# A change to a kernel

A Trainium2 kernel in Tile. Each change is traced through the code before it is run; then its result is given, and at the end why.

## The inputs

From the reference program:

~~~python
kernel_name = 'mk_seq_preln_d2_jaxref_r4_9938b0'
~~~

The reference program's inputs, by name, type and shape:

~~~text
L0_attn_x: float32 [4, 1024, 256]
L0_attn_W_qkv: float32 [256, 768]
L0_attn_W_out: float32 [256, 256]
L0_ffn_gate_w: float32 [256, 8]
L0_ffn_gate_b: float32 [8]
L0_ffn_rw1: float32 [8, 256, 512]
L0_ffn_rb1: float32 [8, 512]
L0_ffn_rw2: float32 [8, 256, 512]
L0_ffn_rb2: float32 [8, 512]
L0_ffn_rw3: float32 [8, 512, 256]
L0_ffn_rb3: float32 [8, 256]
L0_ffn_sw1: float32 [2, 256, 512]
L0_ffn_sb1: float32 [2, 512]
L0_ffn_sw2: float32 [2, 256, 512]
L0_ffn_sb2: float32 [2, 512]
L0_ffn_sw3: float32 [2, 512, 256]
L0_ffn_sb3: float32 [2, 256]
L1_attn_wq: float32 [256, 256]
L1_attn_bq: float32 [256]
L1_attn_wk: float32 [256, 256]
L1_attn_bk: float32 [256]
L1_attn_wv: float32 [256, 256]
L1_attn_bv: float32 [256]
L1_attn_wo: float32 [256, 256]
L1_attn_bo: float32 [256]
L1_attn_gamma: float32 [256]
L1_attn_beta: float32 [256]
L1_ffn_gate_w: float32 [256, 8]
L1_ffn_experts: float32 [8, 256, 256]
~~~

## The kernel

This version passes the check below. Parts that the changes do not touch are left out, as marked.

~~~python
from contextlib import ExitStack
import concourse.bass as bass
import concourse.tile as tile
from concourse import mybir
from concourse._compat import with_exitstack
from concourse.masks import make_identity
F32 = mybir.dt.float32
F32R = mybir.dt.float32r
BF16 = mybir.dt.bfloat16
I32 = mybir.dt.int32
U32 = mybir.dt.uint32
AF = mybir.ActivationFunctionType
ALU = mybir.AluOpType
AX = mybir.AxisListType
PSUM = bass.MemoryType.PSUM
P = 128
D = 256
NB = 4
S = 1024
NT = NB * S // P
UT = 4
UN = UT * P
NU = NT // UT
H = 16
DH = 16
WIN = 64
E = 8
FF = 512
NF = FF // P
CAP = S // E
RB_LOG = 8
RB = 1 << RB_LOG
RBLOCKS = 2 * NT * P // RB + E - 1
EPS = 1e-5
CLIP = 1e-6
NEG = -1e30
# ... lines 37 to 70 left out
):
    nc = tc.nc
    mm = nc.tensor.matmul
    const = ctx.enter_context(tc.tile_pool(name="const", bufs=1))
    small = ctx.enter_context(tc.tile_pool(name="small", bufs=3))
    env = {}
    def open_psum(stack, **tags):
        env["ps"] = {
            tag: (stack.enter_context(tc.tile_pool(name=f"ps_{tag}", bufs=bufs, space=PSUM, reuse_waits="tile")), banks)
            for tag, (banks, bufs) in tags.items()
        }
    def psum(tag):
        pool, banks = env["ps"][tag]
        return pool.tile([P, 512 * banks], F32, tag=tag, name=f"ps_{tag}")
    def two_banks():
        return psum("two")
    def y_bank():
        return psum("y")
    def one_bank():
        return psum("one")
# ... lines 91 to 93 left out
    for i in range(NT):
        xt = const.tile([P, D], F32, tag=f"x{i}", name=f"x{i}")
        nc.sync.dma_start(out=xt, in_=x_rows[i * P : (i + 1) * P, :])
        x_t.append(xt)
    ident = const.tile([P, P], F32, tag="ident", name="ident")
    make_identity(nc, ident)
    identb = const.tile([P, P], BF16, tag="identb", name="identb")
    make_identity(nc, identb)
    eps_t = const.tile([P, 1], F32, tag="eps", name="eps_t")
    nc.vector.memset(eps_t, EPS)
    Q_PARTS = (0, 0, 0, 1, 1, 2)
    K_PARTS = (0, 1, 2, 0, 1, 0)
    def inverse_root(dst, var):
        n = var.shape[1]
        def tiny(name, dtype=F32):
            return small.tile([P, n], dtype, tag=f"{name}{n}", name=name)
# ... lines 110 to 118 left out
    def statistics(tiles):
        n = len(tiles)
        mv = small.tile([P, n, 2], F32, tag="mvn", name="mvn")
        for j, t in enumerate(tiles):
            st = small.tile([P, 6], F32, tag="st", name="st")
            nc.vector.bn_stats(st, t)
            nc.vector.bn_aggr(mv[:, j, :], st)
        rstd = small.tile([P, n], F32, tag="rstdn", name="rstdn")
        inverse_root(rstd, mv[:, :, 1])
        return mv, rstd
    def transposed(tiles):
        tp = one_bank()
        for jj in range(2):
            for kc in range(2):
                nc.tensor.transpose(
                    tp[:, kc * D + jj * P : kc * D + (jj + 1) * P],
                    tiles[jj][:, kc * P : (kc + 1) * P],
                    ident,
                )
        return tp.rearrange("p (k t) -> p k t", k=2)
    def split_transposed(tiles, pool, bufs=None):
        n = len(tiles) * P
        xh = pool.tile([P, 2, n], F32R, tag="xh", name="xh", bufs=bufs)
        xl = pool.tile([P, 2, n], F32R, tag="xl", name="xl", bufs=bufs)
        for j2 in range(len(tiles) // 2):
            split_pair(xh, xl, j2, tiles)
        return xh, xl
    def split_pair(xh, xl, j2, tiles):
        src = transposed(tiles[2 * j2 : 2 * j2 + 2])
        hi = xh[:, :, j2 * D : (j2 + 1) * D]
        nc.scalar.copy(hi, src)
        nc.vector.tensor_tensor(xl[:, :, j2 * D : (j2 + 1) * D], src, hi.bitcast(F32), ALU.subtract)
    def mm3(dst, lhs, rhs, lcols, rcols, first=True, last=True):
        n = 0
        for kc in range(2):
            for a, b in ((0, 0), (0, 1), (1, 0)):
                mm(
                    dst,
                    lhsT=lhs[a][:, kc, lcols],
                    rhs=rhs[b][:, kc, rcols],
                    start=(first and n == 0),
                    stop=(last and n == 5),
                )
                n += 1
    def three_parts(dst, src, bias=None):
        left = env["p"].tile([P, 512], F32, tag="left3", name="left3", bufs=2)
        if bias is None:
            nc.scalar.copy(dst[:, 0], src)
            nc.vector.tensor_tensor(left, src, dst[:, 0], ALU.subtract)
        else:
            nc.scalar.activation(dst[:, 0], src, AF.Identity, bias=bias)
            nc.vector.scalar_tensor_tensor(left, src, bias, dst[:, 0], ALU.add, ALU.subtract)
        nc.scalar.copy(dst[:, 1], left)
        nc.gpsimd.tensor_tensor(dst[:, 2], left, dst[:, 1], ALU.subtract)
    def bf16_parts(dst, src):
        left = small.tile([P, src.shape[1]], F32, tag="left", name="left")[: src.shape[0]]
        nc.vector.tensor_copy(dst[:, 0], src)
        nc.vector.tensor_tensor(left, src, dst[:, 0], ALU.subtract)
        nc.vector.tensor_copy(dst[:, 1], left)
        nc.vector.tensor_tensor(dst[:, 2], left, dst[:, 1], ALU.subtract)
    def head_rows(pool, w, name):
        t = pool.tile([P, 2, D], F32, name=name)
        for r in range(4):
            nc.scalar.dma_start(
                out=t[32 * r : 32 * r + 32],
                in_=w.rearrange("(r g x) e -> r x g e", r=4, g=2)[r],
            )
        return t
    def scale_shift(dst, lo, hi):
        n = hi - lo
        mv = small.tile([P, n, 2], F32, tag=f"mv{n}", name="mv")
        for j in range(n):
            st = small.tile([P, 6], F32, tag="st", name="st")
            nc.vector.bn_stats(st, x_t[lo + j])
            nc.vector.bn_aggr(mv[:, j, :], st)
        inverse_root(dst[:, 0, lo:hi], mv[:, :, 1])
        nc.vector.scalar_tensor_tensor(
            dst[:, 1, lo:hi], mv[:, :, 0], -1.0, dst[:, 0, lo:hi], ALU.mult, ALU.mult
        )
    def normal(dst, i, st):
        nc.scalar.activation(
            dst, x_t[i], AF.Identity, bias=st[:, 1, i : i + 1], scale=st[:, 0, i : i + 1]
        )
    def normalised_context(oT):
        q = env["p"].tile([P, 2, 2, 2, 2, 32], F32, tag="oq", name="oq", bufs=2)
        nc.vector.transpose(q.rearrange("p a g s b c -> p (a g s b c)"), oT)
        rec = small.tile([P, 16, 1], F32, tag="recn", name="recn")
        flat = q.rearrange("p a g s b c -> p (a g s b) c")
        nc.vector.reciprocal(rec, flat[:, :, DH : DH + 1])
        o = env["p"].tile([P, 2, 2, 2, 2, DH], F32, tag="on", name="on", bufs=2)
# ... lines 209 to 216 left out
        cT = env["p"].tile([P, 2, P], F32, tag="cTn", name="cTn", bufs=2)
# ... lines 218 to 221 left out
    dram0 = ctx.enter_context(tc.tile_pool(name="d0", bufs=1, space=bass.MemoryType.DRAM))
    x_rout = dram0.tile([RBLOCKS * RB, D], F32, name="x_rout")
    y_rout = dram0.tile([RBLOCKS * RB, D], F32, name="y_rout")
    pick_row = const.tile([P, 2, NT], I32, tag="pick_row", name="pick_row")
    pick_gate = const.tile([P, 2, NT], F32, tag="pick_gate", name="pick_gate")
    stat_f = const.tile([P, 2, NT], F32, tag="stat_f", name="stat_f")
    lg = const.tile([P, NT, E], F32, tag="lg", name="lg")
    with ExitStack() as lc:
        wpool = lc.enter_context(tc.tile_pool(name="a0_w", bufs=1))
        pool = env["p"] = lc.enter_context(tc.tile_pool(name="a0", bufs=2))
        dram = lc.enter_context(tc.tile_pool(name="a0_d", bufs=2, space=bass.MemoryType.DRAM))
        open_psum(lc, two=(2, 2), one=(1, 4))
        VT = 2
        VN = VT * P
        NV = NT // VT
        w_hi = wpool.tile([P, 2, 3 * D], F32R, name="w_hi")
        w_lo = wpool.tile([P, 2, 3 * D], F32R, name="w_lo")
        for m in range(3):
            cols = slice(m * D, (m + 1) * D)
            raw = pool.tile([P, 2, D], F32, tag="xh", name="raw")
# ... lines 242 to 248 left out
        gw = wpool.tile([P, 2, E], F32, name="gw")
        nc.scalar.dma_start(out=gw, in_=gate0_w.rearrange("(k p) e -> p k e", p=P))
        gb = wpool.tile([P, 1, E], F32, name="gb")
        nc.gpsimd.dma_start(out=gb[:, 0], in_=gate0_b.partition_broadcast(P))
        mask_q, mask_k = [], []
        for first in range(2):
            mq = wpool.tile([P, 2, 192], BF16, name=f"mask_q{first}")
# ... lines 256 to 264 left out
            mk = wpool.tile([P, 8, WIN], BF16, name=f"mask_k{first}")
# ... lines 266 to 280 left out
        for n in range(4):
            q_st.append(wpool.tile([P, H, VN], BF16, name=f"q0_st{n}"))
            kt = wpool.tile([P, H, WIN + VN], BF16, name=f"k0_st{n}")
            nc.gpsimd.memset(kt[96:], -1.0)
            k_st.append(kt)
            vt = wpool.tile([P, 2 * VT, H, 32], F32, name=f"v0_st{n}")
            nc.gpsimd.memset(vt.rearrange("p w h c -> p (w h) c")[:, :, DH:], 1.0)
            v_st.append(vt)
        zeros = wpool.tile([P, 1, D], F32, name="zeros")
        nc.gpsimd.memset(zeros, 0.0)
        ZB = RBLOCKS * RB // P // 6
        stat0 = wpool.tile([P, 2, NT], F32, name="stat0")
        def clear_rows(n: int):
            nc.sync.dma_start(
                out=x_rout[n * ZB * P : (n + 1) * ZB * P].rearrange("(j p) d -> p j d", p=P),
                in_=zeros.to_broadcast([P, ZB, D]),
            )
        def begins(u: int) -> bool:
            return u % (S // VN) == 0
        def prepare(u: int):
            n = u % 4
            if u % 4 == 0:
                scale_shift(stat0, VT * u, VT * (u + 4))
                yield
            if begins(u):
                nc.gpsimd.memset(k_st[n][:96, :, :WIN], 0.0)
                nc.gpsimd.memset(v_st[n][:WIN, 0, :, :DH], 0.0)
            else:
                nc.gpsimd.tensor_scalar(
                    k_st[n][:96, :, :WIN], k_st[(u - 1) % 4][:96, :, VN:], 1.0, 0.0, ALU.mult, ALU.add
                )
            tiles = []
            for j in range(VT):
                xn = pool.tile([P, D], F32, tag="xnu", name="xnu", bufs=2 * VT)
                normal(xn, VT * u + j, stat0)
                tiles.append(xn)
            yield
            xh, xl = split_transposed(tiles, pool)
            yield
            pss, all_parts = [], []
            for m in range(2):
                ps = one_bank()
                for h2 in range(2):
                    lo = m * D + h2 * P
                    mm3(ps[:, h2 * VN : (h2 + 1) * VN], w0, (xh, xl), slice(lo, lo + P), slice(0, VN))
                pss.append(ps)
                yield
                parts = pool.tile([P, 3, 2, VN], BF16, tag="parts", name="parts")
                three_parts(parts.rearrange("p i h t -> p i (h t)"), ps)
                all_parts.append(parts)
            vt = v_st[n]
            ps = one_bank()
            for j in range(VT):
                mm3(ps[:, j * D : (j + 1) * D], (xh, xl), w0, slice(j * P, (j + 1) * P), slice(2 * D, 3 * D))
            yield
            for j in range(VT):
                nc.scalar.copy(
                    vt[:, 2 * j + 1, :, :DH],
                    ps[:, j * D : (j + 1) * D].rearrange("p (h d) -> p h d", h=H),
                )
            for m, parts_of in enumerate((Q_PARTS, K_PARTS)):
                scratch = dram.tile([3, D, VN], BF16, tag=f"qk{m}", name=f"qk{m}")
                nc.sync.dma_start(
                    out=scratch.rearrange("i (h p) t -> p (i h) t", h=2),
                    in_=all_parts[m].rearrange("p i h t -> p (i h) t"),
                )
                dst = q_st[n] if m == 0 else k_st[n][:, :, WIN:]
                for blk, i in enumerate(parts_of):
                    nc.sync.dma_start(
                        out=dst[DH * blk : DH * blk + DH],
                        in_=scratch[i].rearrange("(c d) t -> d c t", d=DH),
                    )
                yield
            for j in range(VT):
                if j > 0 or not begins(u):
                    src = vt[WIN:, 2 * j - 1] if j else v_st[(u - 1) % 4][WIN:, 2 * VT - 1]
                    nc.sync.dma_start(out=vt[:WIN, 2 * j], in_=src)
                nc.sync.dma_start(out=vt[WIN:, 2 * j], in_=vt[:WIN, 2 * j + 1])
        tops = {}
        def maxima(u: int, j: int, n: int):
            q, k = q_st[u % 4], k_st[u % 4]
            if n == 0:
                tops[u, j] = small.tile([P, H], F32, tag="tops", name="tops")
            sc = two_banks()
            for b in range(2):
                dst = sc[:, b * 512 : b * 512 + 384]
                for s in range(2):
                    h = 4 * n + 2 * b + s
                    mm(
                        dst[:, s * 192 : (s + 1) * 192],
                        lhsT=q[:96, h, j * P : (j + 1) * P],
                        rhs=k[:96, h, j * P : j * P + 192],
                        start=(s == 0), stop=False, skip_group_check=True,
                    )
                mm(
                    dst, lhsT=identb, rhs=mask_q[int(begins(u) and j == 0)],
                    start=False, stop=True, skip_group_check=True,
                )
            nc.vector.tensor_reduce(
                tops[u, j][:, 4 * n : 4 * n + 4],
                sc.rearrange("p (b c) -> p b c", b=2)[:, :, :384].rearrange("p b (s k) -> p b s k", s=2),
                AX.X,
                ALU.max,
            )
            if n == 3:
                streams.append(top_rows(u, j))
        def top_rows(u: int, j: int):
            q = q_st[u % 4]
            mp = small.tile([P, 3, H], BF16, tag="mp", name="mp")
            bf16_parts(mp, tops.pop((u, j)))
            yield
            ps = env["ps"]["one"][0].tile([3 * H, P], BF16, tag="one", name="mT_ps")
            nc.tensor.transpose(ps, mp.rearrange("p i h -> p (i h)"), identb)
            mT = small.tile([3 * H, P], BF16, tag="mT", name="mT")
            nc.scalar.copy(mT, ps)
            yield
            scratch = dram.tile([3, H, P], BF16, tag="m_d", name="m_d", bufs=4)
            nc.gpsimd.dma_start(out=scratch.rearrange("i h t -> (i h) t"), in_=mT)
            nc.gpsimd.dma_start(out=q[96:99, :, j * P : (j + 1) * P], in_=scratch)
        held = {}
        def weights(u: int, j: int, w: int):
# ... lines 402 to 418 left out
            pt = pool.tile([P, H, WIN], F32, tag="pT", name="pT", bufs=3)
            nc.scalar.activation(pt.rearrange("p h q -> p (h q)"), sc, AF.Exp)
            return pt
        def sums(u: int, j: int, pts):
            oT = one_bank()
            for w in range(2):
# ... lines 425 to 444 left out
        def gate(u: int):
# ... lines 446 to 449 left out
            for j in range(VT):
                xn = pool.tile([P, D], F32, tag="xnu", name="xnu", bufs=2 * VT)
# ... lines 452 to 454 left out
            xT = pool.tile([P, 2, VN], F32, tag="left3", name="xT")
# ... lines 456 to 474 left out
        streams = []
        def step():
            for s in list(streams):
                if next(s, streams) is streams:
                    streams.remove(s)
# ... lines 480 to 497 left out
    with ExitStack() as lc:
        wpool = lc.enter_context(tc.tile_pool(name="f0_w", bufs=1))
        epool = lc.enter_context(tc.tile_pool(name="f0_e", bufs=2))
        pool = lc.enter_context(tc.tile_pool(name="f0", bufs=2))
        NE = E + 2
        open_psum(lc, two=(2, 2), one=(1, 2), y=(1, 2))
        def split(raw, hi, lo, engines=("vector", "vector"), scale=None):
            if scale is not None:
                nc.scalar.mul(raw, raw, scale)
            if engines[0] == "gpsimd":
                nc.gpsimd.tensor_scalar(hi, raw, 1.0, 0.0, ALU.mult, ALU.add)
            elif engines[0] == "scalar":
                nc.scalar.copy(hi, raw)
            else:
                nc.vector.tensor_copy(hi, raw)
            getattr(nc, engines[1]).tensor_tensor(lo, raw, hi.bitcast(F32), ALU.subtract)
        def load_expert(w1, w2, w3, engines, scale=None):
            parts = []
            for n, w in enumerate((w1, w2, w3)):
                shape = [P, 2, FF] if n < 2 else [P, NF, D]
                raw = epool.tile(shape, F32, tag=f"raw{n}", name="raw", bufs=1)
                nc.sync.dma_start(out=raw, in_=w)
                hi = epool.tile(shape, F32R, tag=f"hi{n}", name="hi")
                lo = epool.tile(shape, F32R, tag=f"lo{n}", name="lo")
                split(raw, hi, lo, engines[n], scale if n == 2 else None)
                parts.append((hi, lo))
            return parts
# ... lines 525 to 536 left out
        gp = gc.enter_context(tc.tile_pool(name="f0_g", bufs=1))
        b3_raw = gp.tile([3 * NE, D], F32, name="b3_raw")
# ... lines 539 to 541 left out
        b3 = wpool.tile([3 * NE, D], F32R, name="b3")
        b3_lo = gp.tile([3 * NE, D], F32, name="b3_lo")
# ... lines 544 to 547 left out
        bT = wpool.tile([P, NE, 2, NF], F32, name="bT")
        for n, (rb, sb) in enumerate(((rb1, sb1), (rb2, sb2))):
            b_raw = gp.tile([NE, FF], F32, tag="b_raw", name="b_raw")
# ... lines 551 to 561 left out
        bT_d = dram0.tile([E, P, 2 * NF], F32, name="bT_d")
# ... lines 563 to 566 left out
        def t3(name, dtype=F32):
            return gp.tile([P, NT, E], dtype, name=name)
        def t2(name):
            return gp.tile([P, NT, 1], F32, name=name)
        def wide(a):
            return a.to_broadcast([P, NT, E])
        down_i = wpool.tile([P, E], I32, name="down_i")
        nc.gpsimd.iota(down_i, pattern=[[-1, E]], base=E, channel_multiplier=0)
        down = wpool.tile([P, 1, E], F32, name="down")
        v.tensor_copy(down[:, 0, :], down_i)
        before = wpool.tile([P, P], BF16, name="before")
# ... lines 578 to 582 left out
        ones_b = wpool.tile([P, P], BF16, name="ones_b")
        nc.gpsimd.memset(ones_b, 1.0)
        block_i = wpool.tile([P, RBLOCKS], I32, name="block_i")
        nc.gpsimd.iota(block_i, pattern=[[1, RBLOCKS]], base=0, channel_multiplier=0)
        block = wpool.tile([P, RBLOCKS, 1], F32, name="block")
# ... lines 588 to 628 left out
        step = 1
# ... lines 630 to 635 left out
        blocks_i = gp.tile([P, 1, E], I32, name="blocks_i")
        cnt = gp.tile([P, 1, E], F32, name="cnt")
# ... lines 638 to 640 left out
        ends = [gp.tile([P, 1, E], F32, name=f"ends{n}") for n in range(2)]
        v.tensor_copy(ends[0], blocks_i)
        first = gp.tile([P, 1, E], F32, name="first")
        v.tensor_scalar(first, ends[0], -1.0, None, ALU.mult)
        a, b = ends
        step = 1
# ... lines 647 to 652 left out
        first_row = gp.tile([P, 1, E], F32, name="first_row")
        v.tensor_scalar(first_row, first, float(RB), None, ALU.mult)
        v.tensor_tensor(row, row, first_row.to_broadcast([P, NT, E]), ALU.add)
        rows_f = gp.tile([P, 2, NT], F32, name="rows_f")
# ... lines 657 to 662 left out
        cmp = gp.tile([P, RBLOCKS, E], F32, name="cmp")
# ... lines 664 to 669 left out
        of_f = gp.tile([P, RBLOCKS], F32, name="of_f")
        v.tensor_reduce(of_f, cmp, AX.X, ALU.add)
        v.tensor_scalar(of_f, of_f, -1.0, None, ALU.add)
        block_of = wpool.tile([P, RBLOCKS], I32, name="block_of")
        v.tensor_copy(block_of, of_f)
        share = gp.tile([P, NT, NE], F32, name="share")
        nc.gpsimd.memset(share, 0.5)
        v.tensor_tensor(share[:, :, :E], both, pr, ALU.mult)
        sh = wpool.tile([P, NT, 3 * NE], F32R, name="sh")
# ... lines 679 to 682 left out
        spool = lc.enter_context(tc.tile_pool(name="f0_s", bufs=2))
        def hidden(w, x, bias, f, n, hi_engine):
            ps = two_banks()
            for m in range(2):
                mm3(ps[:, m * n : (m + 1) * n], w[m], x, slice(f * P, (f + 1) * P), slice(0, n))
            act = spool.tile([P, n], F32, tag="act", name="act")
            nc.scalar.activation(act, ps[:, :n], AF.Silu, bias=bias[:, 0, f : f + 1])
            glu = spool.tile([P, n], F32, tag="glu", name="glu")
            v.scalar_tensor_tensor(glu, ps[:, n : 2 * n], bias[:, 1, f : f + 1], act, ALU.add, ALU.mult)
            gh = spool.tile([P, n], F32R, tag=f"gh{n}", name="gh", bufs=3 * UN // n)
            gl = spool.tile([P, n], F32R, tag=f"gl{n}", name="gl", bufs=3 * UN // n)
            split(glu, gh, gl, (hi_engine, "vector"))
            return gh, gl
        no_rows = wpool.tile([1, 512], BF16, name="no_rows")
        nc.gpsimd.memset(no_rows, 0.0)
        def half(banks, j):
            return banks[j // 2][:, (j % 2) * D : (j % 2 + 1) * D]
        def outward(dst, g, w3, f, j, first, last):
            for t, (a, b) in enumerate(((0, 0), (0, 1), (1, 0))):
                mm(
                    dst,
                    lhsT=g[a][:, j * P : (j + 1) * P],
                    rhs=w3[b][:, f],
                    start=(first and t == 0),
                    stop=(last and t == 2),
                    skip_group_check=True,
                )
        chunks = [(e, f) for e in range(2) for f in range(NF)]
        for u in range(NU):
            tiles = []
            for j in range(UT):
                i = u * UT + j
                xn = spool.tile([P, D], F32, tag="xn", name="xn", bufs=2 * UT)
# ... lines 716 to 745 left out
            shT = spool.tile([3 * NE, UN], F32R, tag="shT", name="shT")
# ... lines 747 to 759 left out
        def ready(j: int):
            e = nc.sync.value_load(block_of[0:1, j : j + 1], min_val=0, max_val=E - 1)
            one = bass.ds(e, 1)
            xr = pool.tile([P, RB // P, D], F32, tag="xr", name="xr")
# ... lines 764 to 766 left out
            bias = pool.tile([P, 2, NF], F32, tag="bias", name="bias")
# ... lines 768 to 778 left out
        def finish(j: int, w, gs):
            ps = y_bank()
            for k in range(RB // P):
                for f in range(NF):
                    outward(half([ps], k), gs[f], w[2], f, k, f == 0, f == NF - 1)
            y = spool.tile([P, RB // P, D], F32, tag="glu", name="y")
            nc.scalar.copy(y.rearrange("p k d -> p (k d)"), ps)
            nc.sync.dma_start(
                out=y_rout[j * RB : (j + 1) * RB].rearrange("(k p) d -> p k d", p=P), in_=y
            )
        now, waiting = ready(0), None
        for j in range(RBLOCKS):
            w, x2, bias = now
            gs = []
            for f in range(NF):
                gs.append(hidden(w, x2, bias, f, RB, "scalar"))
                if f == 0 and waiting is not None:
                    finish(*waiting)
                if f == 0 and j + 1 < RBLOCKS:
                    now = ready(j + 1)
            waiting = (j, w, gs)
        finish(*waiting)
    def gathered(i: int):
        ygs = []
        for k in range(2):
            yg = env["p"].tile([P, D], F32, tag="xnu", name="yg", bufs=UT)
            nc.gpsimd.indirect_dma_start(
                out=yg[:, :],
                out_offset=None,
                in_=y_rout[:, :],
                in_offset=bass.IndirectOffsetOnAxis(ap=pick_row[:, k, i : i + 1], axis=0),
            )
            ygs.append(yg)
        return ygs
    def combine(i: int, ygs):
        for k in range(2):
            nc.vector.scalar_tensor_tensor(
                x_t[i], ygs[k], pick_gate[:, k, i : i + 1], x_t[i], ALU.mult, ALU.add
            )
    f1 = ctx.enter_context(tc.tile_pool(name="f1", bufs=1))
    f1_d = ctx.enter_context(tc.tile_pool(name="f1_d", bufs=1, space=bass.MemoryType.DRAM))
    BE = NB * E
    TB = S // P
    xn_d = [f1_d.tile([S, D], F32, name=f"xn_d{b}") for b in range(NB)]
    y_d = [f1_d.tile([E * CAP, D], F32, name=f"y_d{b}") for b in range(NB)]
    gw1 = f1.tile([P, 2, E], F32, name="gw1")
    nc.sync.dma_start(out=gw1, in_=gate1_w.rearrange("(k p) e -> p k e", p=P))
    ones = f1.tile([P, P], F32, name="ones")
    nc.gpsimd.memset(ones, 1.0)
    stat3, gates = stat_f, lg
    slot_gate = f1.tile([P, BE], F32, name="slot_gate")
    slot_tok = f1.tile([P, BE], F32, name="slot_tok")
    slot_row = f1.tile([P, BE], I32, name="slot_row")
    streams = []
    def step():
        env["step"] += 1
        for s in list(streams):
            if next(s, streams) is streams:
                streams.remove(s)
    def turn(n=3, rank=1):
        env["tickets"] += 1
        ticket = (rank, env["tickets"])
        env["queue"].append(ticket)
        while env["step"] < env["free"] or min(env["queue"]) != ticket:
            yield
        env["queue"].remove(ticket)
        env["free"] = env["step"] + n
    def gates_of(u: int):
        i = u * UT
        scale_shift(stat3, i, i + UT)
        yield
        for j2 in range(UT // 2):
            tiles = []
            for j in (2 * j2, 2 * j2 + 1):
                xn = env["p"].tile([P, D], F32, tag="xnu", name="xn3", bufs=UT)
                normal(xn, i + j, stat3)
                t = (i + j) % TB
                nc.sync.dma_start(out=xn_d[(i + j) // TB][t * P : (t + 1) * P], in_=xn)
                tiles.append(xn)
            yield
            yield from turn(2, 2)
            xT = env["p"].tile([P, 2, D], F32, tag="left3", name="xT3")
            nc.scalar.copy(xT, transposed(tiles))
            yield
            yield from turn(2, 2)
            ps = one_bank()
            for jj in range(2):
                for kc in range(2):
                    mm(
                        ps[:, jj * E : (jj + 1) * E],
                        lhsT=xT[:, kc, jj * P : (jj + 1) * P],
                        rhs=gw1[:, kc],
                        start=(kc == 0),
                        stop=(kc == 1),
                    )
            yield
            nc.vector.tensor_scalar(
                gates[:, i + 2 * j2 : i + 2 * j2 + 2],
                ps[:, : 2 * E].rearrange("p (j e) -> p j e", j=2),
                CLIP,
                None,
                ALU.max,
            )
        env["gated"] = u
    def choose(b0: int, b1: int):
        nb = b1 - b0
# ... lines 885 to 887 left out
        for _ in range(8):
            part = small.tile([P, nb, E], F32, tag=f"part{nb}", name="part")
# ... lines 890 to 895 left out
            rc = small.tile([P, nb, 1, E], F32, tag=f"rc{nb}", name="rc")
            nc.vector.reciprocal(rc[:, :, 0], ps[:, :n].rearrange("p (b e) -> p b e", b=nb))
            nc.vector.tensor_tensor(by_seq, by_seq, rc.to_broadcast([P, nb, TB, E]), ALU.mult)
            rsum = small.tile([P, nb * TB, 1], F32, tag=f"rsum{nb}", name="rsum")
# ... lines 900 to 902 left out
            nc.vector.tensor_tensor(g, g, rsum.to_broadcast([P, nb * TB, E]), ALU.mult)
        while not env["roomy"]:
            yield
        by_tile = env["p"].tile([P, TB, n], F32, tag="left3", name="by_tile")
# ... lines 907 to 910 left out
        cur = env["p"].tile([n, S], F32, tag="raw0", name="cur", bufs=1)
        for hf in range(2):
            yield from turn(2, 2)
            ps = one_bank()
            for t in range(4):
                nc.tensor.transpose(ps[:n, t * P : (t + 1) * P], by_tile[:, 4 * hf + t, :], ident)
            nc.scalar.copy(cur[:, hf * 512 : (hf + 1) * 512], ps[:n])
            yield
        top_v = env["p"].tile([n, CAP], F32, tag="y", name="top_v", bufs=UT + 1)
        top_i = env["p"].tile([n, CAP], U32, tag="y", name="top_i", bufs=UT + 1)
        for k in range(CAP // 8):
            eight = slice(8 * k, 8 * k + 8)
            nc.vector.max(out=top_v[:, eight], in_=cur)
            yield
            nc.vector.max_index(out=top_i[:, eight], in_max=top_v[:, eight], in_values=cur)
            yield
            if k < CAP // 8 - 1:
                nxt = env["p"].tile([n, S], F32, tag=f"raw{(k + 1) % 2}", name="cur", bufs=1)
                nc.vector.match_replace(
                    out=nxt, in_to_replace=top_v[:, eight], in_values=cur, imm_value=-1.0
                )
                cur = nxt
                yield
        top_f = env["p"].tile([n, CAP], F32, tag="y", name="top_f", bufs=UT + 1)
        nc.vector.tensor_copy(top_f, top_i)
        yield
        yield from turn(2, 2)
        ps = one_bank()
        nc.tensor.transpose(ps[:, :n], top_v, ident[:n, :n])
        nc.tensor.transpose(ps[:, n : 2 * n], top_f, ident[:n, :n])
        yield
        slots = slice(b0 * E, b1 * E)
# ... lines 943 to 946 left out
        for e in range(E):
            w = env["p"].tile([P, 2, D], F32, tag=("xh", "xl")[e % 2], name="w_e", bufs=env["w_bufs"])
            nc.sync.dma_start(out=w, in_=experts[e].rearrange("(k p) f -> p k f", p=P))
            for b in range(b0, b1):
                while env["open"] >= env["most_open"]:
                    yield
                env["open"] += 1
                streams.append(expert(b, e, w))
                yield
    def expert(b: int, e: int, w):
        n = b * E + e
        xg = env["p"].tile([P, D], F32, tag="xnu", name="xg", bufs=UT)
        nc.gpsimd.indirect_dma_start(
            out=xg[:, :],
            out_offset=None,
            in_=xn_d[b][:, :],
            in_offset=bass.IndirectOffsetOnAxis(ap=slot_row[:, n : n + 1], axis=0),
        )
        yield
        yield
        yield from turn(2, 2)
        ps = one_bank()
        for kc in range(2):
            nc.tensor.transpose(ps[:, kc * P : (kc + 1) * P], xg[:, kc * P : (kc + 1) * P], ident)
        xgT = env["p"].tile([P, 2, P], F32, tag="left3", name="xgT")
        nc.scalar.copy(xgT.rearrange("p k t -> p (k t)"), ps[:, :D])
        yield
        yield from turn(2, 2)
        ps = one_bank()
        for kc in range(2):
            mm(ps[:, :D], lhsT=xgT[:, kc], rhs=w[:, kc], start=(kc == 0), stop=(kc == 1))
        yield
        yg = env["p"].tile([P, D], F32, tag="vx", name="yg", bufs=env["vx"])
        nc.scalar.activation(yg, ps[:, :D], AF.Copy, scale=slot_gate[:, n : n + 1])
        nc.sync.dma_start(out=y_d[b][e * CAP : (e + 1) * CAP, :], in_=yg)
        env["open"] -= 1
    with ExitStack() as lc:
        wpool = lc.enter_context(tc.tile_pool(name="a1_w", bufs=1))
        pool = env["p"] = lc.enter_context(tc.tile_pool(name="a1", bufs=2))
        dram = lc.enter_context(tc.tile_pool(name="a1_d", bufs=2, space=bass.MemoryType.DRAM))
        HN = S // H
        open_psum(lc, two=(2, 3), one=(1, 1), o=(1, 1))
        UH = UN // HN
        GH = 4
        NG = NT * P // HN // GH
        wqkv = []
        for n, (w, f) in enumerate(((wq, DH**-0.5), (wk, None), (wv, None))):
            raw = pool.tile([P, 2, D], F32, tag=("xh", "xl")[n % 2], name="raw", bufs=1)
            nc.sync.dma_start(out=raw, in_=w.rearrange("(k p) e -> p k e", p=P))
            hi = wpool.tile([P, 2, D], F32R, name=f"w1_hi{n}")
            lo = wpool.tile([P, 2, D], F32R, name=f"w1_lo{n}")
            if f is not None:
                nc.scalar.mul(raw, raw, f)
            nc.vector.tensor_copy(hi, raw)
            nc.vector.tensor_tensor(lo, raw, hi.bitcast(F32), ALU.subtract)
            wqkv.append((hi, lo))
        wo_t = head_rows(wpool, wo, "wo1")
        b_cols = []
        for n, b in enumerate((bq, bk)):
            t = wpool.tile([P, 2], F32, name=f"b1_{n}")
            with nc.allow_non_contiguous_dma(reason="256 values once"):
                nc.sync.dma_start(out=t, in_=b.rearrange("(k p) -> p k", p=P))
            b_cols.append(t)
        nc.vector.tensor_scalar(b_cols[0], b_cols[0], DH**-0.5, None, ALU.mult)
        rows_b = []
        for n, a in enumerate((gamma, beta, bo)):
            t = wpool.tile([P, D], F32, name=f"rows_b{n}")
# ... lines 1014 to 1016 left out
        bv_f = wpool.tile([3, D], F32, name="bv_f")
        nc.gpsimd.dma_start(out=bv_f, in_=bv.partition_broadcast(3))
        bv_p = wpool.tile([3, 3, D], BF16, name="bv_p")
        bf16_parts(bv_p, bv_f)
        bv3 = wpool.tile([3, D], BF16, name="bv3")
        for i in range(3):
            nc.sync.dma_start(out=bv3[i : i + 1], in_=bv_p[i : i + 1, i])
        ones3 = wpool.tile([3, P], BF16, name="ones3")
        nc.gpsimd.memset(ones3, 1.0)
        q_st, k_st, v_st = [], [], []
        for n in range(3):
            q_st.append(wpool.tile([P, GH, H, HN], BF16, name=f"q_st{n}"))
            kt = wpool.tile([P, GH, H, HN], BF16, name=f"k_st{n}")
            nc.gpsimd.memset(kt[96:], -1.0)
            k_st.append(kt)
            vt = wpool.tile([P, 2, GH // 2, 8, 32], F32, name=f"v_st{n}")
            nc.gpsimd.memset(vt.rearrange("p a j k c -> p (a j k) c")[:, :, DH:], 1.0)
            v_st.append(vt)
        stat1 = wpool.tile([P, 2, NT], F32, name="stat1")
        def prepare(u: int):
            begun = env["step"]
            ygs = []
            for j in range(UT):
                ygs.append(gathered(u * UT + j))
                yield
                if j:
                    combine(u * UT + j - 1, ygs[j - 1])
            yield
            combine(u * UT + UT - 1, ygs[-1])
            yield
# ... lines 1047 to 1049 left out
            for j in range(UT):
                xn = pool.tile([P, D], F32, tag="xnu", name="xnu", bufs=UT)
                normal(xn, u * UT + j, stat1)
                tiles.append(xn)
            yield
            xh = pool.tile([P, 2, UN], F32R, tag="xh", name="xh", bufs=1)
            xl = pool.tile([P, 2, UN], F32R, tag="xl", name="xl", bufs=1)
            for j2 in range(UT // 2):
                yield from turn()
                split_pair(xh, xl, j2, tiles)
            raws = []
            for n, parts_of in enumerate((Q_PARTS, K_PARTS)):
                scratch = dram.tile([3, D, UN], BF16, tag=f"qk{n}", name=f"qk{n}")
                parts = pool.tile([P, 3, 2, UN], BF16, tag="parts", name="parts", bufs=1)
                for h2 in range(2):
                    yield from turn()
                    ps = one_bank()
                    mm3(ps, wqkv[n], (xh, xl), slice(h2 * P, (h2 + 1) * P), slice(0, UN))
                    yield
                    three_parts(parts[:, :, h2], ps, b_cols[n][:, h2 : h2 + 1])
                    yield
                nc.sync.dma_start(
                    out=scratch.rearrange("i (h p) t -> p (i h) t", h=2),
                    in_=parts.rearrange("p i h t -> p (i h) t"),
                )
                raw = pool.tile([96, H, UN], BF16, tag=f"raw{n}", name=f"raw{n}", bufs=1)
                for blk, i in enumerate(parts_of):
                    nc.sync.dma_start(
                        out=raw[DH * blk : DH * blk + DH],
                        in_=scratch[i].rearrange("(c d) t -> d c t", d=DH),
                    )
                raws.append(raw)
            for g in (2 * u, 2 * u + 1):
                while env["step"] < begun + (GH * 8 + 4 if g % 2 else 20):
                    yield
                vt = v_st[g % 3]
                vx = pool.tile([P, 2, 8, DH], F32, tag="vx", name="vx", bufs=1)
                yield from turn()
                ps = one_bank()
                for j in range(2):
                    t = 2 * (g % 2) + j
                    dst = ps[:, j * D : (j + 1) * D]
                    mm3(dst, (xh, xl), wqkv[2], slice(t * P, (t + 1) * P), slice(0, D), last=False)
                    mm(dst, lhsT=ones3, rhs=bv3, start=False, stop=True)
                yield
                src = ps.rearrange("p (j k c d) -> p j k c d", j=2, c=2, d=DH)
                for a in range(2):
                    rows = slice(64 * a, 64 * a + 64)
                    nc.scalar.copy(vt[rows, a, :, :, :DH], src[rows, :, :, a])
                    nc.scalar.copy(vx[rows], src[rows, :, :, 1 - a])
                yield
                for a in range(2):
                    nc.sync.dma_start(
                        out=vt[64 - 64 * a : 128 - 64 * a, a, :, :, :DH].rearrange(
                            "p j k d -> p (j k) d"
                        ),
                        in_=vx[64 * a : 64 * a + 64].rearrange("p j k d -> p (j k) d"),
                    )
                for hh in range(GH):
# ... lines 1109 to 1115 left out
                    yield
            env["roomy"] = u == NU - 1
        tops = {}
        def maxima(g: int, hh: int, qt: int):
            q, k_ = q_st[g % 3][:, hh], k_st[g % 3][:, hh]
            if (hh % 2, qt) == (0, 0):
                tops[g] = small.tile([P, 2, 8], F32, tag="tops", name="tops")
            sc = two_banks()
            for kk in range(2):
                mm(
                    sc[:, kk * 512 : (kk + 1) * 512],
                    lhsT=q[:96, 2 * qt : 2 * qt + 2].rearrange("p c t -> p (c t)"),
                    rhs=k_[:96, 8 * kk : 8 * kk + 8].rearrange("p c t -> p (c t)"),
                    start=True,
                    stop=True,
                )
            nc.vector.tensor_reduce(tops[g][:, hh % 2, qt : qt + 1], sc, AX.X, ALU.max)
            if (hh % 2, qt) == (1, 7):
                streams.append(top_rows(g, hh - 1, tops.pop(g)))
        def top_rows(g: int, hh: int, top):
            mp = small.tile([P, 3, 16], BF16, tag="mp", name="mp")
# ... lines 1137 to 1139 left out
            ps = env["ps"]["one"][0].tile([48, P], BF16, tag="one", name="mT_ps")
            nc.tensor.transpose(ps, mp.rearrange("p i n -> p (i n)"), identb)
            yield
            mT = small.tile([48, P], BF16, tag="mT", name="mT")
            nc.scalar.copy(mT, ps)
            yield
            scratch = dram.tile([3, 2, H, HN], BF16, tag="m_d", name="m_d", bufs=4)
# ... lines 1147 to 1151 left out
        def weights(g: int, hh: int, k: int):
# ... lines 1153 to 1162 left out
            pt = pool.tile([P, 1024], F32, tag="pT", name="pT", bufs=4)
            nc.scalar.activation(pt, sc, AF.Exp)
            return pt
        held = {}
        def sums(g: int, hh: int, k: int, pt):
            if (hh % 2, k) == (0, 0):
                held["oT"] = psum("o")
# ... lines 1170 to 1177 left out
            if (hh % 2, k) == (1, 7):
                streams.append(output(g * GH // 2 + hh // 2, held.pop("oT")))
        def output(i: int, oT):
            oT_s = pool.tile([P, 512], F32, tag="left3", name="oT_s")
            nc.scalar.copy(oT_s, oT)
            yield
            y = pool.tile([P, D], F32, tag="y", name="y", bufs=UT + 1)
# ... lines 1185 to 1203 left out
            for j in range(UT):
# ... lines 1205 to 1211 left out
                yield
            streams.append(gates_of(i // UT))
        env.update(step=0, free=0, tickets=0, queue=[], open=0, most_open=2, gated=-1, roomy=False, w_bufs=1, vx=1)
        waiting, chosen = [], []
        UB = NU // NB
        for g in range(-2, NG):
            if g % 2 == 0 and g + 2 < NG:
                streams.append(prepare(g // 2 + 1))
            for n in range(GH * 8):
                step()
                if 0 <= g + 1 < NG:
                    maxima(g + 1, n // 8, n % 8)
                if g >= 0:
                    waiting.append((g, n // 8, n % 8, weights(g, n // 8, n % 8)))
                    if len(waiting) > (3 if waiting[0][1] % 2 == 0 and waiting[0][2] < 1 else 2):
                        sums(*waiting.pop(0))
                    if len(waiting) > 2 and waiting[0][2] > 0:
                        sums(*waiting.pop(0))
                if env["gated"] == NU - UB - 1 and not chosen:
                    chosen.append(choose(0, NB - 1))
                    streams.append(chosen[0])
        for w in waiting:
            sums(*w)
        while env["gated"] < NU - 1 or len(streams) > 0:
            step()
    with ExitStack() as lc:
        wpool = lc.enter_context(tc.tile_pool(name="f1_w", bufs=1))
        pool = env["p"] = lc.enter_context(tc.tile_pool(name="f1_p", bufs=2))
        open_psum(lc, two=(2, 2), one=(1, 4))
        env.update(w_bufs=2, vx=4, most_open=4)
        place_i = wpool.tile([P, S], I32, name="place_i")
        nc.gpsimd.iota(place_i, pattern=[[1, S]], base=0, channel_multiplier=0)
        place = wpool.tile([P, S], F32, name="place")
        nc.vector.tensor_copy(place, place_i)
        slot_i = wpool.tile([P, BE], I32, name="slot_i")
        nc.gpsimd.iota(slot_i, pattern=[[0, BE]], base=1, channel_multiplier=1)
        slot_col = wpool.tile([P, BE, BE], BF16, name="slot_col")
# ... lines 1249 to 1252 left out
        number_i = wpool.tile([P, E], I32, name="number_i")
        nc.gpsimd.iota(number_i, pattern=[[1, E]], base=0, channel_multiplier=0)
        number = wpool.tile([P, 1, E], F32, name="number")
        nc.vector.tensor_copy(number[:, 0, :], number_i)
        first_slot = wpool.tile([P, 1, E], F32, name="first_slot")
        nc.vector.tensor_scalar(first_slot, number, float(CAP), -1.0, ALU.mult, ALU.add)
        def collect(b0: int, b1: int):
            nb = b1 - b0
            n0, nn = b0 * E, nb * E
            rank_ps = two_banks()
            for n in range(nn):
                hot = pool.tile([P, S], BF16, tag="hot", name="hot", bufs=3)
# ... lines 1265 to 1274 left out
            rankT = wpool.tile([nn, S], F32, name=f"rankT{b0}")
# ... lines 1276 to 1282 left out
            TBB = TB * nb
            def t3(name):
                return wpool.tile([P, TBB, E], F32, name=f"{name}{b0}")
# ... lines 1286 to 1291 left out
            best = wpool.tile([P, TBB, 1], F32, name=f"best{b0}")
# ... lines 1293 to 1296 left out
            taken = wpool.tile([P, TBB], F32, name=f"taken{b0}")
            nc.vector.tensor_scalar(taken, best[:, :, 0], E - 0.5, None, ALU.is_gt)
            src_f = wpool.tile([P, TBB], F32, name=f"src_f{b0}")
            nc.vector.tensor_reduce(src_f, key, AX.X, ALU.add)
            nc.vector.tensor_tensor(src_f, src_f, taken, ALU.mult)
            src_row = wpool.tile([P, TBB], I32, name=f"src_row{b0}")
            nc.vector.tensor_copy(src_row, src_f)
            yield
            for b in range(b0, b1):
                for t in range(TB):
                    i, n = b * TB + t, t * nb + b - b0
                    yr = pool.tile([P, D], F32, tag="yr", name="yr", bufs=6)
# ... lines 1309 to 1316 left out
                    )
                    nc.sync.dma_start(out=out_rows[i * P : (i + 1) * P, :], in_=yr)
                    yield
        last = choose(NB - 1, NB)
# ... lines 1321 to 1325 left out
        for _ in collect(NB - 1, NB):
            pass
_INS = [
# ... lines 1329 to 1336 left out
_OUTS = [((NB, S, D), "float32")]
def kernel(**inputs):
# ... lines 1339 to 1345 left out
    for name in _INS:
        a = _np.ascontiguousarray(inputs[name])
        arrays[f"in_{name}_dram"] = a
        args.append(nc.dram_tensor(f"in_{name}_dram", a.shape, _mybir.dt.from_np(a.dtype), kind="ExternalInput").ap())
    for i, (shape, dtype) in enumerate(_OUTS):
        dt = _mybir.dt.from_np(_np.dtype(dtype))
        args.append(nc.dram_tensor(f"out_{i}_dram", shape, dt, kind="ExternalOutput").ap())
# ... lines 1353 to 1358 left out
~~~

## The check

Each version is built for the chip and then run in the instruction-level simulator with its race detector on. The run must end, and the outputs must be finite and agree with the reference within bounds. A version can fail by a data race, a semaphore race, a deadlock, NaN or inf, wrong values, a read of memory that it has not written, or a refusal by the build. The simulator fills memory that was never written with NaN and refuses most reads of bytes that still belong to an earlier tile. Tile gives a tile its slot at its first write; tiles of one tag take their slots in the order in which the code first writes them, while other ready work may be reordered; a deadlock over slots is found when the kernel is built.

## Change 1, to the kernel above

~~~diff
--- before.py
+++ after.py
@@ -850,7 +850,7 @@
         for j2 in range(UT // 2):
             tiles = []
             for j in (2 * j2, 2 * j2 + 1):
-                xn = env["p"].tile([P, D], F32, tag="xnu", name="xn3", bufs=UT)
+                xn = env["p"].tile([P, D], F32, tag="y", name="xn3", bufs=UT + 1)
                 normal(xn, i + j, stat3)
                 t = (i + j) % TB
                 nc.sync.dma_start(out=xn_d[(i + j) // TB][t * P : (t + 1) * P], in_=xn)
@@ -1033,17 +1033,15 @@
             nc.gpsimd.memset(vt.rearrange("p a j k c -> p (a j k) c")[:, :, DH:], 1.0)
             v_st.append(vt)
         stat1 = wpool.tile([P, 2, NT], F32, name="stat1")
+        def fetch(u: int):
+            for i in range(u * UT, (u + 1) * UT):
+                ygs = gathered(i)
+                for _ in range(4):
+                    yield
+                combine(i, ygs)
+                yield
         def prepare(u: int):
             begun = env["step"]
-            ygs = []
-            for j in range(UT):
-                ygs.append(gathered(u * UT + j))
-                yield
-                if j:
-                    combine(u * UT + j - 1, ygs[j - 1])
-            yield
-            combine(u * UT + UT - 1, ygs[-1])
-            yield
             scale_shift(stat1, u * UT, (u + 1) * UT)
             yield
             tiles = []
@@ -1214,10 +1212,14 @@
         env.update(step=0, free=0, tickets=0, queue=[], open=0, most_open=2, gated=-1, roomy=False, w_bufs=1, vx=1)
         waiting, chosen = [], []
         UB = NU // NB
+        for _ in fetch(0):
+            pass
         for g in range(-2, NG):
             if g % 2 == 0 and g + 2 < NG:
                 streams.append(prepare(g // 2 + 1))
             for n in range(GH * 8):
+                if g % 2 and n == 8 and g // 2 + 2 < NU:
+                    streams.append(fetch(g // 2 + 2))
                 step()
                 if 0 <= g + 1 < NG:
                     maxima(g + 1, n // 8, n % 8)
~~~

### Trace

1. The diff, in order.
- `gates_of`: `xn3` moves from tag `xnu` (bufs 4) to tag `y` (bufs `UT + 1` = 5). Both are SBUF, `[P, D]` F32.
- New generator `fetch(u)`: gathers and combines tiles 4u..4u+3. It touches `xnu`, `x_t`, `pick_row`, `pick_gate` and `y_rout`.
- `prepare`: its gathers and combines go, so `scale_shift(stat1, ...)` runs in its first step.
- Main section: `fetch(0)` is drained before the loop, and `fetch(g // 2 + 2)` is appended at odd g, n == 8.

2. Is every chunk fetched exactly once? NT = 32, NU = 8, HN = 64, NG = 16. `fetch(0)` runs up front. At g = -1, `g % 2` is 1 and `g // 2` is -1, so `fetch(1)` is appended. g = 1 gives `fetch(2)`, g = 5 gives `fetch(4)` and g = 11 gives `fetch(7)`. At g = 13 the index is 8, and `< NU` stops it. That covers chunks 0 to 7 once each, with no double combine into `x_t`.

3. Is a fetch traced completely before its `prepare`? `fetch(1)` is appended before `step()` at g = -1, n = 8. Its first call gathers tile 4. Calls at n = 9, 10 and 11 use up the other yields, and n = 12 combines. The later combines fall at n = 17, 22 and 27, and n = 28 ends the stream. `prepare(1)` is appended at g = 0, n = 0. Likewise `fetch(7)` ends at g = 11, n = 28, and `prepare(7)` starts at g = 12. `scale_shift` and `normal` therefore read `x_t` after `combine` wrote it in code order, and Tile orders the read after the write.

4. Operands of `fetch(0)`: `gathered` uses `env["p"]`, which was set to the `a1` pool at the start of this block. `y_rout` was filled by every `finish(j)` of the previous block. The gather is an indirect DMA from GpSimd, the engine the Trainium skill assigns to indirect DMAs in its DMA page. That page also says two DMAs on one queue are not ordered without a completion wait, but Tile tracks the DRAM tile and supplies that wait. `pick_row` and `pick_gate` live in `const`; their writers are in omitted lines, as they were for the old gather. The combine has SBUF operands only and a `[P, 1]` scalar, which is legal on VectorE.

5. Slots of `xnu`. `fetch` writes two `yg` tiles, combines them five steps later, then writes two more, so at most two of its tiles are open out of four. `prepare` writes four `xnu` tiles. They are released by `split_pair` under `turn()`, in the opening part of an even g. The next `fetch` starts 40 steps after that `prepare` began. The drained `fetch(0)` completes each pair before the next. `xg` of `expert` comes only after `choose`, long after `fetch(7)`. No wait in this tag needs a later tile of the same tag.

6. Does the earlier start of `prepare` overwrite a ring of three? `begun` is still the step of its first call, and the guards `begun + 20` and `begun + GH * 8 + 4` = `begun + 36` remain.
For group 2u the write to `v_st[2u % 3]` comes at or after step 20 of loop 2u-2. The old tenant is group 2u-3, whose last `sums` leaves `waiting` by about n = 2 of loop 2u-2.
For group 2u+1 the write comes at or after n = 4 of loop 2u-1. The old tenant 2u-2 drains by about n = 2 there. Both guards hold without the removed yields.

7. Tag `y` now carries `y` of `output`, `xn3`, and `top_v`, `top_i`, `top_f`. All use bufs 5, and all fit the `[P, D]` slot. Could five live tiles block a sixth whose release needs the single `one` bank? The body of `output` is partly left out; four `y` tiles of a chunk may be held until the fourth arrives.
Outputs fall every 16 steps, the last of a chunk near n = 2 of an even g. `gates_of` follows it. Its rank-2 turns are delayed by `prepare`'s rank-1 turns, among others, until roughly n = 30. The second `xn3` pair is then transposed by about n = 41.
In that time the next chunk has written y at n = 18 and possibly n = 34. That makes two y tiles plus two `xn3` tiles, four of five. The fourth y of the next chunk is about 64 steps after the previous one. The first pair is transposed in code order before the second pair is written, so only two `xn3` tiles need to be open.

8. The same tag late, with `choose(0, 3)`. `choose` starts after `gated == 5`, around g = 13, and runs eight rounds whose yields are partly left out. It then writes `top_v` and `top_i`, held for about 47 steps.
With `gates_of(6)` in g = 14 the worst count is two top tiles, two `xn3` and y of tile 28, which is five. With `gates_of(7)`, after its y tiles are released, it is two top tiles, two `xn3` and `top_f`, again five. Each `xn3` pair drains through its own transpose and DMA, without any later `y` tile.

9. Correction to the comfort of step 8: y tiles 28 to 31 beside `top_v` and `top_i` could already reach six if all four are held. That pressure has no `xn3` in it. The change moves it only by shortening `prepare` about six steps, which lets `gated` reach 5 a little sooner. The omitted rounds of `choose` and lines of `output` decide it, so a small risk of deadlock stays open.

10. Is `xn3` still ordered for its readers? The DMA to `xn_d` and both transposes read the tile object, and release waits for all of them. The later gather from `xn_d[b]` follows in code order. PSUM use is unchanged, SBUF does not grow, and `gates_of(7)` finishes before the `a1` pool closes, since the loop waits for `gated` to reach `NU - 1`.

11. Weighing: the order of values is closed by the 28-step count against the 32-step loop, and the ring reuse by the unchanged `begun` guards. The riskiest new access is `xn3` in tag `y`. It is closed by `transposed(tiles)` coming before the next pair, with at most five tiles open in the traced windows. The remaining doubt is a slot deadlock near the end of the block. The forecast is a pass.

Verdict before the run: it passes the check (chance of passing: 75 in 100).

### Result

The version deadlocked.

~~~text
DeadlockException: Deadlock detected!
Tile w_e_26458 (needed by I-26459, InstDMACopy from kernel.py::949) is waiting for a slot of tag 'xh' of pool 'a1' (bufs=1); all of that tag's slots are held by w_e_26255.
Tile w_e_26511 (needed by I-26512, InstDMACopy from kernel.py::949) is waiting for a slot of tag 'xl' of pool 'a1' (bufs=1); all of that tag's slots are held by w_e_26382.
Tile w_e_27269 (needed by I-27270, InstDMACopy from kernel.py::949) is waiting for a slot of tag 'xh' of pool 'f1_p' (bufs=2); all of that tag's slots are held by w_e_27244, w_e_27252.
Tile w_e_27286 (needed by I-27287, InstDMACopy from kernel.py::949) is waiting for a slot of tag 'xl' of pool 'f1_p' (bufs=2); all of that tag's slots are held by w_e_27246, w_e_27258.
Tile xg_26513 (needed by I-26516, InstDMACopy from kernel.py::959) is waiting for a slot of tag 'xnu' of pool 'a1' (bufs=4); all of that tag's slots are held by xg_26449, xg_26461, xg_26481, xg_26496.
Tile ps_one_26437 (needed by I-26438, InstMatmult from kernel.py::977) is waiting for a slot of tag 'one' of pool 'ps_one' (bufs=1); all of that tag's slots are held by ps_one_26431.
Tile xT3_26430 (needed by I-26436, InstTensorCopy from kernel.py::861) is waiting for a slot of tag 'left3' of pool 'a1' (bufs=2); all of that tag's slots are held by xgT_26423, xgT_26428.
If the tiles on a line above must be live at the same time, raise bufs= for their tag or give some of them another tag.
  line 1355, in kernel: with _tile.TileContext(nc, schedule_with_timeline_sim=True) as tc:
~~~

## Trying a fix

`xT3_26430` lacks a `left3` slot; `xgT_26423` and `xgT_26428` hold both. The numbers around I-26436 show that its copy reads `ps_one_26431`, so that transpose keeps the only `one` bank. The matmul I-26438 that would release an `xgT` needs the bank as `ps_one_26437`: a cycle. The other lines queue behind it. In `expert` the second `turn(2, 2)` takes a fresh ticket, so another expert and then `gates_of`, with older tickets, go between copy and matmul. The change likely set this off by removing the gather yields of `prepare`, which moves `choose` and its experts against `gates_of`. A repair must let each matmul follow its own transposes before another turn. Rank 0 there does so without more SBUF; `gates_of` alone then leaves one waiting `xT3`.

~~~diff
--- before.py
+++ after.py
@@ -972,5 +972,5 @@
         nc.scalar.copy(xgT.rearrange("p k t -> p (k t)"), ps[:, :D])
         yield
-        yield from turn(2, 2)
+        yield from turn(2, 0)
         ps = one_bank()
         for kc in range(2):
~~~

After its transposes at step s an expert queues rank 0 at s + 1, while `free` is s + 2, so its matmul takes the next turn. At most one `xgT` waits for a matmul, which leaves `gates_of` a slot. Tile sizes and counts stay. Experts start after `roomy`, so no `prepare` is delayed; an `output` may wait one more turn. Left-out bank users and a hidden fault in tag `y` remain as risks, so a pass is likely. Chance of passing: 82 in 100.

The patched version passed the check.

The run confirms that the cycle is gone and that no second fault lay behind it; it was not run on a chip. The patch cures the fault for the check and keeps all of change 1. It is not the only possible repair, as "must" above suggests: the message itself names more `bufs=` or another tag for tiles that are live together. It gives up turns of other streams between an expert's copy and its matmul. The second `turn(2, 2)` in `gates_of`, where `xT3` waits for its matmul, could take rank 0 too, untested. What moved the steps partly rests on left-out lines.

## Why change 1 failed

The deciding rule is that of the check: a slot goes to a tile at its first write, and tiles of one tag are first written in code order. The trace order of the streams therefore fixes who gets the bank, and reordering other ready work cannot undo a bad order. `turn` spaces the users of the bank, but ties no transpose to its own matmul. The kernel before the change had the same lines in `expert` and no printed guard; likely only its step timing protected them.

On a chip. The build stops while the instructions are being ordered, so no program exists and nothing reaches a chip.

The trace in hindsight. The forecast of a pass was wrong. Step 8 says "Each `xn3` pair drains through its own transpose and DMA, without any later `y` tile". That holds for tag `y`, but it followed only that tag. The transpose's PSUM tile is freed by a copy that needs `left3`, and no step listed who holds that tag.

The printed code was enough to find the possible cycle, though not whether the shifted steps would reach it: `left3` in both `expert` and `gates_of`, pool `a1` with `bufs=2`, `most_open=2`, `one=(1, 1)`, and a new ticket for every turn.

Step 9 put the remaining deadlock risk on six tiles in `y`; the message has no line for that tag, and the patched version passed with `y` untouched. Step 10's "PSUM use is unchanged" counted tiles but not the order in which streams take the single bank. Step 9 did see that the change shifts the streams' steps, but did not apply that shift to `turn`. Step 11 was right to leave a doubt about slots near the end of the block, but it named `xn3` in tag `y` as the riskiest access, while the cycle lies in lines that the diff does not touch.

Step 5 has a slip without effect: by `for _ in range(4): yield` a pair is combined four steps after its gather, as step 3 counts (n = 8 to n = 12), not five. Which part of the shift tipped the order was not run.

To carry over. When a change shifts when interleaved streams run, look for a cycle among the tags they share, of two tags or more, in which streams fill one tag while they wait for the next. Here one stream held the only `one` bank while wanting `left3`, and two others held `left3` while wanting `one`.
